# A change to a kernel

A Trainium2 kernel in Tile. Each change is traced through the code before it is run; then its result is given, and at the end why.

## The inputs

From the reference program:

~~~python
kernel_name = 'mk_adaln_d1_jaxref_r8_81eb31'
~~~

The reference program's inputs, by name, type and shape:

~~~text
L0_attn_x: float32 [32, 256, 128]
L0_attn_Wq: float32 [128, 128]
L0_attn_Wk: float32 [128, 128]
L0_attn_Wv: float32 [128, 256]
L0_attn_Wg: float32 [128, 256]
L0_attn_gk_w1: float32 [128, 16]
L0_attn_gk_w2: float32 [16, 128]
L0_attn_gk_b2: float32 [128]
L0_attn_g_norm_w: float32 [64]
L0_attn_Wo: float32 [256, 128]
L0_ffn_norm1_w: float32 [128]
L0_ffn_norm2_w: float32 [128]
L0_ffn_Wq: float32 [128, 128]
L0_ffn_Wdkv: float32 [64, 128]
L0_ffn_Wuk: float32 [128, 64]
L0_ffn_Wuv: float32 [128, 64]
L0_ffn_Wo: float32 [128, 128]
L0_ffn_ln_g: float32 [64]
L0_ffn_ln_b: float32 [64]
L0_ffn_gate_w: float32 [4, 128]
L0_ffn_gate_b: float32 [4]
L0_ffn_W1: float32 [4, 512, 128]
L0_ffn_b1: float32 [4, 512]
L0_ffn_W2: float32 [4, 128, 512]
L0_ffn_b2: float32 [4, 128]
L0_c: float32 [32, 128]
L0_wmod: float32 [128, 768]
~~~

## The kernel

This version passes the check below.

~~~python
from contextlib import ExitStack
import concourse.bass as bass
import concourse.tile as tile
from concourse import mybir
from concourse._compat import with_exitstack
F32 = mybir.dt.float32
BF16 = mybir.dt.bfloat16
AF = mybir.ActivationFunctionType
ALU = mybir.AluOpType
AX = mybir.AxisListType
PSUM = bass.MemoryType.PSUM
P = 128
L = 256
GH, GDK, GDV = 4, 32, 64
CH = 64
AH, AD = 16, 8
NE, FF = 4, 512
FC = FF // P
LAT = 64
NEG = -(2.0 ** 120)
T = 2 * L
NT = T // P
N_PARTS = {"gla": 17, "attention": 33, "moe": 21}
def bc(ap, at, n):
    out = ap.unsqueeze(at)
    shape = list(out.shape)
    shape[at] = n
    return out.to_broadcast(shape)
@with_exitstack
def adaln_block(ctx: ExitStack, tc: tile.TileContext, d, out):
    nc = tc.nc
    x_d = d["x"]
    B = x_d.shape[0]
    NSTEP = B // 2
    const = ctx.enter_context(tc.tile_pool(name="const", bufs=1))
    dram = ctx.enter_context(tc.tile_pool(name="dram", bufs=1, space=bass.MemoryType.DRAM))
    nc.scalar.preload_act_table_set("natural_log_exp_and_others")
    def load(name, shape, eng):
        t = const.tile(list(shape), F32, tag="w_" + name, name="w_" + name)
        eng.dma_start(t, d[name])
        return t
    cs = load("consts", [P, 1924], nc.sync)
    ident = cs[:, 0:128]
    lu16 = cs[:, 128:256]
    su16 = cs[:, 256:384]
    cmask = cs[:, 384:512]
    bd = cs[:, 512:768]
    tri = cs[:, 768:896]
    cosq, sinq = cs[:, 896:1152], cs[:, 1152:1408]
    cosk, sink = cs[:, 1408:1664], cs[:, 1664:1920]
    jm = cs[:, 1920:1924]
    cols = load("cols", [P, 21], nc.scalar)
    gnw, n1w, n2w = cols[:, 0:1], cols[:, 1:2], cols[:, 2:3]
    lng, lnb = cols[0:LAT, 3:4], cols[0:LAT, 4:5]
    b1 = cols[:, 5:21]
    gkb = load("gkb", [1, P], nc.scalar)
    a_wg = load("a_wg", [P, L], nc.scalar)
    a_wkv = load("a_wkv", [P, P + L], nc.scalar)
    a_wq = load("a_wq", [P, P], nc.scalar)
    a_wo = load("a_wo", [P, 2, P], nc.scalar)
    f_wq = load("f_wq", [P, 2, P], nc.scalar)
    f_wd = load("f_wd", [P, LAT], nc.scalar)
    f_wk = load("f_wk", [LAT, 2, P], nc.scalar)
    f_wv = load("f_wv", [LAT, P], nc.scalar)
    f_wo = load("f_wo", [P, P], nc.scalar)
    gw = load("gw", [P, NE], nc.scalar)
    b2 = load("b2", [NE, P], nc.scalar)
    gbb = const.tile([P, NE], F32, name="gbb")
    nc.scalar.dma_start(gbb, d["gb"].partition_broadcast(P))
    eps5 = const.tile([P, 1], F32, name="eps5")
    nc.gpsimd.memset(eps5, 1e-5)
    eps6 = const.tile([P, 1], F32, name="eps6")
    nc.gpsimd.memset(eps6, 1e-6)
    one = const.tile([P, 1], F32, name="one")
    nc.gpsimd.memset(one, 1.0)
    ones_row = const.tile([1, P], F32, name="ones_row")
    nc.gpsimd.memset(ones_row, 1.0)
    pri = const.tile([P, NE], F32, name="pri")
    for e in range(NE):
        nc.gpsimd.memset(pri[:, e : e + 1], float(NE - e))
    identb = const.tile([P, P], BF16, name="identb")
    nc.vector.tensor_copy(identb, ident)
    mask = const.tile([P, 4, P], BF16, name="mask")
    nc.vector.tensor_copy(mask, bc(tri, 1, 4))
    def log_sigmoid(ls, z):
        nc.scalar.activation(ls, z, AF.Abs)
        nc.scalar.activation(ls, ls, AF.Exp, scale=-1.0)
        nc.scalar.activation(ls, ls, AF.Ln, bias=one)
        nc.vector.scalar_tensor_tensor(ls, z, 0.0, ls, ALU.min, ALU.subtract)
    saT = const.tile([P, B], F32, name="saT")
    caT = const.tile([P, B], F32, name="caT")
    w12 = const.tile([P, P], F32, name="w12")
    mod_d = dram.tile([B, 4 * P], F32, name="mod_d")
    with tc.tile_pool(name="setup", bufs=1) as setup, tc.tile_pool(
        name="setup_ps", bufs=1, space=PSUM
    ) as setup_ps:
        def temp(name, shape):
            return setup.tile(list(shape), F32, tag=name, name=name)
        cT, wmod = temp("cT", [P, B]), temp("wmod", [P, 6 * P])
        gk1T, gk2 = temp("gk1T", [16, P]), temp("gk2", [16, P])
        for t, n in ((cT, "cT"), (wmod, "wmod"), (gk1T, "gk1T"), (gk2, "gk2")):
            nc.gpsimd.dma_start(t, d[n])
        w12_ps = setup_ps.tile([P, P], F32, name="w12_ps")
        nc.tensor.matmul(w12_ps, lhsT=gk1T, rhs=gk2, start=True, stop=True)
        nc.vector.tensor_copy(w12, w12_ps)
        csl = temp("csl", [P, B])
        log_sigmoid(csl, cT)
        nc.scalar.activation(csl, csl, AF.Exp)
        scT = temp("scT", [P, B])
        nc.vector.tensor_mul(scT, cT, csl)
        modT_ps = setup_ps.tile([P, 2 * B], F32, name="modT_ps")
        for j in range(2):
            nc.tensor.matmul(
                modT_ps[:, j * B : (j + 1) * B], lhsT=wmod[:, j * P : (j + 1) * P], rhs=scT,
                start=True, stop=True,
            )
        nc.vector.tensor_copy(saT, modT_ps[:, 0:B])
        nc.vector.tensor_scalar(caT, modT_ps[:, B : 2 * B], 1.0, None, ALU.add)
        mod_ps = setup_ps.tile([B, 4 * P], F32, name="mod_ps")
        nc.tensor.matmul(mod_ps, lhsT=scT, rhs=wmod[:, 2 * P : 6 * P], start=True, stop=True)
        mrow = temp("mrow", [B, 4, P])
        for j in (0, 3):
            m = mod_ps[:, j * P : (j + 1) * P]
            mag = temp(f"mag{j}", [B, P])
            nc.scalar.activation(mag, m, AF.Abs)
            sg = temp(f"sg{j}", [B, P])
            nc.vector.tensor_scalar(sg, m, 0.0, 2.0, ALU.is_ge, ALU.mult)
            nc.vector.tensor_scalar(sg, sg, -1.0, None, ALU.add)
            nc.vector.scalar_tensor_tensor(mrow[:, j, :], mag, 0.25, sg, ALU.max, ALU.mult)
        nc.vector.tensor_copy(mrow[:, 1, :], mod_ps[:, P : 2 * P])
        nc.vector.tensor_scalar(mrow[:, 2, :], mod_ps[:, 2 * P : 3 * P], 1.0, None, ALU.add)
        nc.sync.dma_start(mod_d, mrow.rearrange("b k f -> b (k f)"))
    w1 = load("w1", [P, NE, FF], nc.scalar)
    w2 = load("w2", [P, NE, FC, P], nc.scalar)
    io = ctx.enter_context(tc.tile_pool(name="io", bufs=2))
    wk = ctx.enter_context(tc.tile_pool(name="wk", bufs=1))
    pp = ctx.enter_context(tc.tile_pool(name="pp", bufs=5))
    hp = ctx.enter_context(tc.tile_pool(name="hp", bufs=8))
    st = ctx.enter_context(tc.tile_pool(name="st", bufs=4))
    ps_sc = ctx.enter_context(tc.tile_pool(name="ps_sc", bufs=4, space=PSUM))
    ps_ge = ctx.enter_context(tc.tile_pool(name="ps_ge", bufs=4, space=PSUM))
    def ps(name):
        return ps_ge.tile([P, 512], F32, tag="ps", name=name)
    def sc(name):
        return ps_sc.tile([P, 512], F32, tag="sc", name=name)
    def rsqrt(v, n, eps, scale, name):
        r = st.tile([P, n], F32, tag=f"r{n}", name=name)
        nc.scalar.activation(r, v, AF.Ln, bias=eps, scale=scale)
        nc.scalar.activation(r, r, AF.Exp, scale=-0.5)
        return r
    def normalise(dst, src, name):
        s6 = st.tile([P, NT, 6], F32, tag="s6", name=f"s6{name}")
        mv = st.tile([P, NT, 2], F32, tag="mv", name=f"mv{name}")
        for i in range(NT):
            nc.vector.bn_stats(s6[:, i, :], src[:, i, :])
        for i in range(NT):
            nc.vector.bn_aggr(mv[:, i, :], s6[:, i, :])
        r = rsqrt(mv[:, :, 1], NT, eps5, 1.0, f"rs{name}")
        for i in range(NT):
            nc.vector.tensor_scalar(
                dst[:, i, :], src[:, i, :], mv[:, i, 0:1], r[:, i : i + 1], ALU.subtract, ALU.mult
            )
    def rms_normalise(dst, src, name):
        sq = wk.tile([P, NT, P], F32, tag="sq", name=f"sq{name}", bufs=2)
        nc.scalar.activation(sq, src, AF.Square)
        ss = st.tile([P, NT], F32, tag="ss", name=f"ss{name}")
        nc.vector.tensor_reduce(ss, sq, AX.X, ALU.add)
        r = rsqrt(ss, NT, eps6, 1.0 / P, f"rr{name}")
        for i in range(NT):
            nc.vector.tensor_scalar(dst[:, i, :], src[:, i, :], r[:, i : i + 1], None, ALU.mult)
    def transposed(src, name, width=P):
        pt = ps(f"tp{name}")
        for i in range(NT):
            nc.tensor.transpose(pt[0:width, i * P : (i + 1) * P], src[:, i, :], ident)
        return pt
    state = {}
    def fetch(s):
        xt = io.tile([P, NT, P], F32, tag="x", name=f"x{s}")
        nc.sync.dma_start(
            xt.rearrange("p (b i) f -> p b i f", b=2),
            x_d[2 * s : 2 * s + 2].rearrange("b (i p) f -> p b i f", p=P),
        )
        mod = io.tile([P, 2, 4, P], F32, tag="mod", name=f"mod{s}", bufs=4)
        nc.sync.dma_start(
            mod.rearrange("p b k f -> p b (k f)"), mod_d[2 * s : 2 * s + 2].partition_broadcast(P)
        )
        state[s] = {"x": xt, "mod": mod}
    def gla(s):
        xt, mod = state[s]["x"], state[s]["mod"]
        xh = wk.tile([P, NT, P], F32, tag="xn", name=f"xh{s}", bufs=2)
        normalise(xh, xt, f"a{s}")
        yield
        pt = transposed(xh, f"a{s}")
        hT = wk.tile([P, T], F32, tag="hT", name=f"hT{s}")
        for b in range(2):
            g = 2 * s + b
            nc.vector.tensor_scalar(
                hT[:, b * L : (b + 1) * L], pt[:, b * L : (b + 1) * L],
                caT[:, g : g + 1], saT[:, g : g + 1], ALU.mult, ALU.add,
            )
        yield
        z = ps(f"z{s}")
        nc.tensor.matmul(z, lhsT=ones_row, rhs=bc(gkb, 1, NT), start=True, stop=False)
        for i in range(NT):
            nc.tensor.matmul(
                z[:, i * P : (i + 1) * P], lhsT=hT[:, i * P : (i + 1) * P], rhs=w12,
                start=False, stop=(i == NT - 1),
            )
        ls = wk.tile([P, 512], F32, tag="ls", name=f"ls{s}")
        log_sigmoid(ls, z)
        yield
        sig = wk.tile([P, 2, 512], F32, tag="sig", name=f"sig{s}")
        for b in range(2):
            g_ps = ps(f"g{s}_{b}")
            for i in range(2):
                t0 = b * L + i * P
                nc.tensor.matmul(
                    g_ps[:, i * L : (i + 1) * L], lhsT=hT[:, t0 : t0 + P], rhs=a_wg,
                    start=True, stop=True,
                )
            log_sigmoid(sig[:, b, :], g_ps)
            nc.scalar.activation(sig[:, b, :], sig[:, b, :], AF.Exp)
            nc.vector.tensor_mul(sig[:, b, :], g_ps, sig[:, b, :])
            yield
        kv = wk.tile([P, NT, P + L], F32, tag="kv", name=f"kv{s}")
        for i in range(NT):
            kv_ps = ps(f"kv{s}_{i}")
            nc.tensor.matmul(
                kv_ps[:, 0 : P + L], lhsT=hT[:, i * P : (i + 1) * P], rhs=a_wkv,
                start=True, stop=True,
            )
            nc.scalar.copy(kv[:, i, :], kv_ps[:, 0 : P + L])
            if i % 2:
                yield
        rev = ps(f"rev{s}")
        nc.tensor.matmul(rev, lhsT=su16, rhs=ls, start=True, stop=True)
        bT = ps(f"bT{s}")
        for i in range(NT):
            nc.tensor.matmul(
                bT[:, i * P : (i + 1) * P], lhsT=ls[:, i * P : (i + 1) * P], rhs=lu16,
                start=True, stop=True,
            )
        kh = wk.tile([P, NT, P], F32, tag="kh", name=f"kh{s}")
        nc.scalar.activation(kh.rearrange("p i f -> p (i f)"), rev, AF.Exp)
        nc.gpsimd.tensor_mul(kh, kv[:, :, 0:P], kh)
        eb = wk.tile([P, T], F32, tag="eb", name=f"eb{s}")
        nc.scalar.activation(eb, bT, AF.Exp)
        kg = wk.tile([P, T], F32, tag="kg", name=f"kg{s}")
        nc.scalar.activation(kg, bT, AF.Exp, scale=-1.0)
        yield
        qT = ps(f"qT{s}")
        nc.tensor.matmul(qT, lhsT=a_wq, rhs=hT, start=True, stop=True)
        kT = ps(f"kT{s}")
        nc.tensor.matmul(kT, lhsT=a_wkv[:, 0:P], rhs=hT, start=True, stop=True)
        qg = wk.tile([P, T], F32, tag="qg", name=f"qg{s}")
        nc.vector.scalar_tensor_tensor(qg, qT, GDK ** -0.5, eb, ALU.mult, ALU.mult)
        nc.vector.tensor_mul(kg, kT, kg)
        yield
        hst = wk.tile([P, 3, 2, L], F32, tag="hst", name=f"hst{s}")
        for c in range(3):
            r0 = (c % 2) * CH
            u = ps(f"u{s}_{c}")
            for b in range(2):
                i = 2 * b + c // 2
                nc.tensor.matmul(
                    u[:, b * L : (b + 1) * L], lhsT=kh[r0 : r0 + CH, i, :],
                    rhs=kv[r0 : r0 + CH, i, P : P + L], start=True, stop=True,
                )
            if c == 0:
                nc.scalar.copy(hst[:, 0].rearrange("p b f -> p (b f)"), u)
            else:
                for b in range(2):
                    last = b * L + c * CH + CH - 1
                    nc.vector.scalar_tensor_tensor(
                        hst[:, c, b, :], hst[:, c - 1, b, :], eb[:, last : last + 1],
                        u[:, b * L : (b + 1) * L], ALU.mult, ALU.add,
                    )
            nc.gpsimd.tensor_mul(hst[:, c], hst[:, c], bc(bd, 1, 2))
        yield
        am = wk.tile([P, GH, NT, P], F32, tag="am", name=f"am{s}")
        a_ps = [sc(f"a{s}_{h}") for h in range(GH)]
        for i in range(NT):
            for h in range(GH):
                nc.tensor.matmul(
                    a_ps[h][:, i * P : (i + 1) * P],
                    lhsT=kg[h * GDK : (h + 1) * GDK, i * P : (i + 1) * P],
                    rhs=qg[h * GDK : (h + 1) * GDK, i * P : (i + 1) * P],
                    start=True, stop=True,
                )
        for h in range(GH):
            nc.vector.tensor_mul(
                am[:, h], a_ps[h].rearrange("p (i t) -> p i t", i=NT), bc(cmask, 1, NT)
            )
        yield
        ss = st.tile([P, 16], F32, tag="oss", name=f"oss{s}")
        op = []
        for b in range(2):
            o = ps(f"o{s}_{b}")
            for i in range(2):
                n = 2 * b + i
                for h in range(GH):
                    nc.tensor.matmul(
                        o[:, i * L + h * GDV : i * L + (h + 1) * GDV],
                        lhsT=am[:, h, n, :], rhs=kv[:, n, P + h * GDV : P + (h + 1) * GDV],
                        start=(i == 0 and h == 0), stop=False,
                    )
                for c in range(2 * i, 2 * i + 2):
                    if c == 0:
                        continue
                    r0 = (c % 2) * CH
                    nc.tensor.matmul(
                        o[r0 : r0 + CH, i * L : (i + 1) * L],
                        lhsT=qg[:, b * L + c * CH : b * L + (c + 1) * CH], rhs=hst[:, c - 1, b, :],
                        start=False, stop=(i == 1),
                    )
            osq = wk.tile([P, 512], F32, tag="sq", name=f"osq{s}_{b}", bufs=2)
            nc.scalar.activation(osq, o, AF.Square)
            nc.vector.tensor_reduce(
                ss[:, b * 8 : (b + 1) * 8], osq.rearrange("p (g e) -> p g e", e=GDV), AX.X, ALU.add
            )
            op.append(o)
            yield
        r = rsqrt(ss, 16, eps5, 1.0 / GDV, f"ro{s}")
        osb = wk.tile([P, 2, 512], F32, tag="osb", name=f"osb{s}")
        for b in range(2):
            nc.vector.tensor_mul(
                osb[:, b].rearrange("p (g e) -> p g e", e=GDV),
                op[b].rearrange("p (g e) -> p g e", e=GDV),
                bc(r[:, b * 8 : (b + 1) * 8], 2, GDV),
            )
            nc.gpsimd.tensor_mul(osb[:, b], osb[:, b], sig[:, b])
        yield
        oT = wk.tile([P, 2, 2, L], F32, tag="oT", name=f"oT{s}")
        for b in range(2):
            t_ps = ps(f"ot{s}_{b}")
            for c in range(2):
                for i in range(2):
                    nc.tensor.transpose(
                        t_ps[:, c * L + i * P : c * L + (i + 1) * P],
                        osb[:, b, i * L + c * P : i * L + (c + 1) * P], ident,
                    )
            nc.scalar.activation(oT[:, b].rearrange("p c t -> p (c t)"), t_ps, AF.Copy, scale=gnw)
            yield
        w_ps = ps(f"wo{s}")
        for b in range(2):
            for i in range(2):
                for c in range(2):
                    n = 2 * b + i
                    nc.tensor.matmul(
                        w_ps[:, n * P : (n + 1) * P], lhsT=oT[:, b, c, i * P : (i + 1) * P],
                        rhs=a_wo[:, c, :], start=(c == 0), stop=(c == 1),
                    )
        x1 = wk.tile([P, NT, P], F32, tag="x1", name=f"x1{s}", bufs=3)
        for b in range(2):
            nc.vector.tensor_mul(
                x1[:, 2 * b : 2 * b + 2, :],
                w_ps[:, b * L : (b + 1) * L].rearrange("p (i f) -> p i f", i=2),
                bc(mod[:, b, 0, :], 1, 2),
            )
        nc.gpsimd.tensor_add(x1, x1, xt)
        state[s]["x1"] = x1
    def attention(s):
        x1, mod = state[s]["x1"], state[s]["mod"]
        h2 = wk.tile([P, NT, P], F32, tag="h2", name=f"h2{s}")
        normalise(h2, x1, f"b{s}")
        h2v = h2.rearrange("p (b i) f -> p b i f", b=2)
        nc.gpsimd.tensor_mul(h2v, h2v, bc(mod[:, :, 2, :], 2, 2))
        nc.gpsimd.tensor_add(h2v, h2v, bc(mod[:, :, 1, :], 2, 2))
        yield
        xn = wk.tile([P, NT, P], F32, tag="xn", name=f"xn{s}", bufs=2)
        rms_normalise(xn, h2, f"b{s}")
        yield
        pt = transposed(xn, f"b{s}")
        xnT = wk.tile([P, T], F32, tag="xnT", name=f"xnT{s}")
        nc.scalar.activation(xnT, pt, AF.Copy, scale=n1w)
        yield
        def rotary(w, rhs, cos, sin, name, dst):
            parts = []
            for j, tab in enumerate((cos, sin)):
                r_ps = ps(f"{name}{j}")
                nc.tensor.matmul(r_ps, lhsT=w[:, j, :], rhs=rhs, start=True, stop=True)
                t = wk.tile([P, 2, L], F32, tag=f"rot{j}", name=f"rot{name}{j}")
                nc.vector.tensor_mul(t, r_ps.rearrange("p (b t) -> p b t", b=2), bc(tab, 1, 2))
                parts.append(t.rearrange("p b t -> p (b t)"))
            nc.gpsimd.tensor_add(dst, parts[0], parts[1])
        l_ps = ps(f"lat{s}")
        for i in range(NT):
            nc.tensor.matmul(
                l_ps[:, i * LAT : (i + 1) * LAT], lhsT=xnT[:, i * P : (i + 1) * P], rhs=f_wd,
                start=True, stop=True,
            )
        lat = wk.tile([P, NT, LAT], F32, tag="lat", name=f"latn{s}")
        normalise(lat, l_ps[:, 0 : NT * LAT].rearrange("p (i f) -> p i f", i=NT), f"l{s}")
        yield
        qT = wk.tile([P, T], F32, tag="aqT", name=f"aqT{s}")
        rotary(f_wq, xnT, cosq, sinq, f"q{s}_", qT)
        yield
        pt = transposed(lat, f"l{s}", LAT)
        latT = wk.tile([LAT, T], F32, tag="latT", name=f"latT{s}")
        nc.vector.tensor_scalar(latT, pt[0:LAT, :], lng, lnb, ALU.mult, ALU.add)
        yield
        kT = wk.tile([P, T], F32, tag="akT", name=f"akT{s}")
        rotary(f_wk, latT, cosk, sink, f"k{s}_", kT)
        km = wk.tile([P, 4, T], F32, tag="km", name=f"km{s}")
        for j in range(4):
            nc.vector.tensor_scalar(km[:, j, :], kT, jm[:, j : j + 1], None, ALU.mult)
        v_ps = ps(f"v{s}")
        for i in range(NT):
            nc.tensor.matmul(
                v_ps[:, i * P : (i + 1) * P], lhsT=latT[:, i * P : (i + 1) * P], rhs=f_wv,
                start=True, stop=True,
            )
        va = wk.tile([P, NT * AH, AD + 1], F32, tag="va", name=f"va{s}")
        nc.gpsimd.memset(va[:, :, AD : AD + 1], 1.0)
        nc.scalar.copy(va[:, :, 0:AD], v_ps.rearrange("p (n e) -> p n e", e=AD))
        att = wk.tile([P, NT, P], F32, tag="att", name=f"att{s}")
        yield
        sets = []
        for b in range(2):
            sets += [(b, 0, 0, 4), (b, 1, 0, 2), (b, 1, 2, 2)]
        def scores(b, qb, j0, per):
            n_k, t0 = qb + 1, b * L
            banks = [sc(f"s{s}_{b}{qb}{j0}_{g}") for g in range(4)]
            for j in range(per):
                for g in range(4):
                    nc.tensor.matmul(
                        banks[g][:, j * n_k * P : (j + 1) * n_k * P],
                        lhsT=qT[g * 32 : g * 32 + 32, t0 + qb * P : t0 + (qb + 1) * P],
                        rhs=km[g * 32 : g * 32 + 32, j0 + j, t0 : t0 + n_k * P],
                        start=(j == 0), stop=False,
                    )
            for g in range(4):
                last = banks[g].rearrange("p (a c k) -> p a c k", a=per, c=n_k)[:, :, qb, :]
                nc.tensor.matmul(last, lhsT=identb, rhs=mask[:, 0:per, :], start=False, stop=True)
            return banks
        def exps(banks, b, qb, j0, per):
            probs, w = [], (qb + 1) * P
            for g in range(4):
                name = f"{s}_{b}{qb}{j0}_{g}"
                nm = st.tile([P, per], F32, tag=f"nm{per}", name=f"nm{name}")
                nc.vector.tensor_reduce(
                    nm, banks[g].rearrange("p (a k) -> p a k", a=per), AX.X, ALU.max, negate=True
                )
                pe = pp.tile([P, 512], F32, tag="pe", name=f"pe{name}", bufs=9)
                for j in range(per):
                    nc.scalar.activation(
                        pe[:, j * w : (j + 1) * w], banks[g][:, j * w : (j + 1) * w], AF.Exp,
                        bias=nm[:, j : j + 1],
                    )
                probs.append(pe)
            return probs
        def turned(pe, name, on_vector):
            t_ps = ps(f"pt{name}")
            for k in range(4):
                nc.tensor.transpose(
                    t_ps[:, k * P : (k + 1) * P], pe[:, k * P : (k + 1) * P], ident
                )
            pT = pp.tile([P, 512], F32, tag="pT", name=f"pT{name}")
            if on_vector:
                nc.vector.tensor_copy(pT, t_ps)
            else:
                nc.scalar.copy(pT, t_ps)
            return pT
        def values(pTs, b, qb, j0, per):
            n_k = qb + 1
            o = ps(f"ao{s}_{b}{qb}{j0}")
            for g in range(4):
                for j in range(per):
                    hd, at = g * 4 + j0 + j, (g * per + j) * (AD + 1)
                    for k in range(n_k):
                        w = j * n_k + k
                        nc.tensor.matmul(
                            o[:, at : at + AD + 1], lhsT=pTs[g][:, w * P : (w + 1) * P],
                            rhs=va[:, (2 * b + k) * AH + hd, :],
                            start=(k == 0), stop=(k == n_k - 1),
                        )
            ov = o[:, 0 : 4 * per * (AD + 1)].rearrange("p (n e) -> p n e", e=AD + 1)
            rs = st.tile([P, 4 * per], F32, tag=f"rsum{per}", name=f"rsum{s}_{b}{qb}{j0}")
            nc.vector.reciprocal(rs, ov[:, :, AD])
            ov = ov.rearrange("p (g j) e -> p g j e", j=per)
            rs = rs.rearrange("p (g j) -> p g j", j=per)
            dst = att[:, 2 * b + qb, :].rearrange("p (g j e) -> p g j e", g=4, e=AD)
            nc.vector.tensor_mul(dst[:, :, j0 : j0 + per, :], ov[:, :, :, 0:AD], bc(rs, 3, AD))
        ahead = probs = exps(scores(*sets[0]), *sets[0])
        yield
        for n, cur in enumerate(sets):
            nxt = sets[n + 1] if n + 1 < len(sets) else None
            if nxt:
                ahead = exps(scores(*nxt), *nxt)
                yield
            pTs = []
            for g in range(4):
                pTs.append(turned(probs[g], f"{s}_{n}_{g}", g % 2))
                if g % 2:
                    yield
            values(pTs, *cur)
            probs = ahead
            yield
        pt = transposed(att, f"c{s}")
        attT = wk.tile([P, T], F32, tag="attT", name=f"attT{s}")
        nc.scalar.copy(attT, pt)
        yield
        w_ps = ps(f"fo{s}")
        for i in range(NT):
            nc.tensor.matmul(
                w_ps[:, i * P : (i + 1) * P], lhsT=attT[:, i * P : (i + 1) * P], rhs=f_wo,
                start=True, stop=True,
            )
        x3 = wk.tile([P, NT, P], F32, tag="x3", name=f"x3{s}", bufs=2)
        nc.vector.tensor_add(x3, w_ps.rearrange("p (i f) -> p i f", i=NT), h2)
        state[s]["x3"] = x3
    def moe(s):
        x1, mod, x3 = (state[s][k] for k in ("x1", "mod", "x3"))
        xn = wk.tile([P, NT, P], F32, tag="xn", name=f"xm{s}", bufs=2)
        rms_normalise(xn, x3, f"d{s}")
        yield
        pt = transposed(xn, f"d{s}")
        xT = wk.tile([P, T], F32, tag="xmT", name=f"xmT{s}")
        nc.scalar.activation(xT, pt, AF.Copy, scale=n2w)
        yield
        g_ps = ps(f"gate{s}")
        for i in range(NT):
            nc.tensor.matmul(
                g_ps[:, i * NE : (i + 1) * NE], lhsT=xT[:, i * P : (i + 1) * P], rhs=gw,
                start=True, stop=True,
            )
        lg = st.tile([P, NT, NE], F32, tag="lg", name=f"lg{s}")
        nc.vector.tensor_add(
            lg, g_ps[:, 0 : NT * NE].rearrange("p (i e) -> p i e", i=NT), bc(gbb, 1, NT)
        )
        mx = st.tile([P, NT], F32, tag="mx", name=f"mx{s}")
        nc.vector.tensor_reduce(mx, lg, AX.X, ALU.max)
        nc.vector.tensor_tensor(lg, lg, bc(mx, 2, NE), ALU.is_equal)
        nc.vector.tensor_mul(lg, lg, bc(pri, 1, NT))
        nc.vector.tensor_reduce(mx, lg, AX.X, ALU.max)
        oh = st.tile([P, NT, NE], F32, tag="oh", name=f"oh{s}")
        nc.vector.tensor_tensor(oh, lg, bc(mx, 2, NE), ALU.is_equal)
        acc = wk.tile([P, NT, P], F32, tag="acc", name=f"acc{s}")
        yield
        hidden = {}
        for e in range(NE + 1):
            if e < NE:
                hidden[e] = []
                for c in range(FC):
                    n = e * FC + c
                    h_ps = ps(f"h{s}_{n}")
                    nc.tensor.matmul(
                        h_ps, lhsT=w1[:, e, c * P : (c + 1) * P], rhs=xT, start=True, stop=True
                    )
                    ht = hp.tile([P, T], F32, tag="ht", name=f"ht{s}_{n}")
                    if n % 2:
                        nc.scalar.activation(ht, h_ps, AF.Relu, bias=b1[:, n : n + 1])
                    else:
                        nc.vector.tensor_scalar(
                            ht, h_ps, b1[:, n : n + 1], 0.0, ALU.add, ALU.max
                        )
                    hidden[e].append(ht)
                    if c % 2:
                        yield
            if e == 0:
                pt = transposed(oh, f"e{s}", NE)
                ohT = wk.tile([NE, T], F32, tag="ohT", name=f"ohT{s}")
                nc.vector.tensor_copy(ohT, pt[0:NE, :])
                yield
                b_ps = ps(f"b2{s}")
                for i in range(NT):
                    nc.tensor.matmul(
                        b_ps[:, i * P : (i + 1) * P], lhsT=ohT[:, i * P : (i + 1) * P], rhs=b2,
                        start=True, stop=True,
                    )
                nc.vector.tensor_add(acc, b_ps.rearrange("p (i f) -> p i f", i=NT), x3)
                continue
            hts = hidden.pop(e - 1)
            y = ps(f"y{s}_{e}")
            for i in range(NT):
                for c in range(FC):
                    nc.tensor.matmul(
                        y[:, i * P : (i + 1) * P], lhsT=hts[c][:, i * P : (i + 1) * P],
                        rhs=w2[:, e - 1, c, :], start=(c == 0), stop=(c == FC - 1),
                    )
                if i % 2:
                    yield
            for i in range(NT):
                nc.vector.scalar_tensor_tensor(
                    acc[:, i, :], y[:, i * P : (i + 1) * P], oh[:, i, e - 1 : e], acc[:, i, :],
                    ALU.mult, ALU.add,
                )
        accv = acc.rearrange("p (b i) f -> p b i f", b=2)
        nc.gpsimd.tensor_mul(accv, accv, bc(mod[:, :, 3, :], 2, 2))
        res = io.tile([P, NT, P], F32, tag="res", name=f"res{s}")
        nc.gpsimd.tensor_add(res, acc, x1)
        nc.sync.dma_start(
            out[2 * s : 2 * s + 2].rearrange("b (i p) f -> p b i f", p=P),
            res.rearrange("p (b i) f -> p b i f", b=2),
        )
        del state[s]
    order = []
    for s in range(NSTEP):
        order.append((s - 2.0, fetch, s, None))
        for part, start in ((gla, s - 1.3), (attention, float(s)), (moe, s + 1.35)):
            n, run = N_PARTS[part.__name__], part(s)
            order += [(start + i / n, part, s, run) for i in range(n)]
    order.sort(key=lambda x: x[0])
    for _, part, s, run in order:
        if run is None:
            part(s)
        else:
            next(run, None)
def _constants():
    import numpy as np
    a = np.arange(P)
    same = (a[:, None] // CH) == (a[None, :] // CH)
    upto = same & (a[:, None] <= a[None, :])
    after = same & (a[:, None] > a[None, :])
    bd = (a[:, None] // GDK) == (np.arange(L)[None, :] // GDV)
    tri = np.where(a[None, :] <= a[:, None], 0.0, NEG)
    half = AD // 2
    freq = (1.0 / np.float32(10000.0) ** (np.arange(half, dtype=np.float32) / np.float32(half)))
    ang = np.arange(L, dtype=np.float32)[None, :] * freq.astype(np.float32)[a % half][:, None]
    cos, sin = np.cos(ang.astype(np.float64)), np.sin(ang.astype(np.float64))
    sin = np.where((a % AD < half)[:, None], -sin, sin)
    sc = AD ** -0.5
    jm = (a[:, None] // AD) % 4 == np.arange(4)[None, :]
    parts = [np.eye(P), upto / 16.0, after / 16.0, upto, bd, tri, cos * sc, sin * sc, cos, sin, jm]
    return np.ascontiguousarray(np.concatenate(parts, axis=1).astype(np.float32))
def kernel(**inputs):
    import numpy as np
    import concourse.bacc as bacc
    from concourse.bass_utils import run_bass_kernel_spmd as run
    w = {k[3:]: np.asarray(v) for k, v in inputs.items()}
    swap = np.arange(P).reshape(AH, 2, AD // 2)[:, ::-1].reshape(P)
    def col(v):
        c = np.zeros((P, 1), v.dtype)
        c[: v.size, 0] = v
        return c
    wq, wk = w["ffn_Wq"], w["ffn_Wuk"]
    arrays = {
        "x": w["attn_x"],
        "cT": w["c"].T,
        "wmod": w["wmod"],
        "consts": _constants(),
        "cols": np.concatenate(
            [
                col(np.concatenate([w["attn_g_norm_w"]] * 2)), col(w["ffn_norm1_w"]),
                col(w["ffn_norm2_w"]), col(w["ffn_ln_g"]), col(w["ffn_ln_b"]),
                w["ffn_b1"].reshape(NE * FF // P, P).T,
            ],
            axis=1,
        ),
        "a_wq": w["attn_Wq"],
        "a_wkv": np.concatenate([w["attn_Wk"], w["attn_Wv"]], axis=1),
        "a_wg": w["attn_Wg"],
        "gk1T": w["attn_gk_w1"].T,
        "gk2": w["attn_gk_w2"],
        "gkb": w["attn_gk_b2"][None, :],
        "a_wo": w["attn_Wo"].reshape(2, P, P).transpose(1, 0, 2),
        "f_wq": np.stack([wq.T, wq[swap].T], axis=1),
        "f_wd": w["ffn_Wdkv"].T,
        "f_wk": np.stack([wk.T, wk[swap].T], axis=1),
        "f_wv": w["ffn_Wuv"].T,
        "f_wo": w["ffn_Wo"].T,
        "gw": w["ffn_gate_w"].T,
        "gb": w["ffn_gate_b"],
        "b2": w["ffn_b2"],
        "w1": w["ffn_W1"].transpose(2, 0, 1),
        "w2": w["ffn_W2"].reshape(NE, P, FF // P, P).transpose(3, 0, 2, 1),
    }
    arrays = {f"in_{k}": np.ascontiguousarray(v) for k, v in arrays.items()}
    nc = bacc.Bacc("TRN2", target_bir_lowering=False, num_devices=1)
    aps = {
        k[3:]: nc.dram_tensor(k, v.shape, mybir.dt.from_np(v.dtype), kind="ExternalInput").ap()
        for k, v in arrays.items()
    }
    shape = w["attn_x"].shape
    out = nc.dram_tensor("out_0", shape, F32, kind="ExternalOutput").ap()
    with tile.TileContext(nc) as tc:
        adaln_block(tc, aps, out)
    r = run(nc, [arrays], core_ids=[0])
    return r.results[0]["out_0"]
~~~

## The check

Each version is built for the chip and then run in the instruction-level simulator with its race detector on. The run must end, and the outputs must be finite and agree with the reference within bounds. A version can fail by a data race, a semaphore race, a deadlock, NaN or inf, wrong values, a read of memory that it has not written, or a refusal by the build. The simulator fills memory that was never written with NaN and refuses most reads of bytes that still belong to an earlier tile. Tile gives a tile its slot at its first write; tiles of one tag take their slots in the order in which the code first writes them, while other ready work may be reordered; a deadlock over slots is found when the kernel is built. The race detector takes semaphore waits and drains, with what follows from them, as order. Queue order serves between TensorE's matmuls and transposes, except in the row-tile case below; on another engine it does not order a compute instruction's write after an earlier compute instruction's read, whatever the distance. It also counts as data races, when nothing orders them, two engines on one PSUM bank and 32-partition quadrant, reads included; two matmuls from different row tiles of one tiling mode into one bank and quadrant; and two Pool instructions in which different Q7 cores both read or both write the same 16 partitions, the cores being counted from each operand's start partition. A wait on an engine's compute instruction covers its earlier compute instructions. Most reads of SBUF or PSUM bytes last written under another tensor's name are refused, padding included.

## Change 1, to the kernel above

~~~diff
--- before.py
+++ after.py
@@ -20,7 +20,7 @@
 NEG = -(2.0 ** 120)
 T = 2 * L
 NT = T // P
-N_PARTS = {"gla": 17, "attention": 33, "moe": 21}
+N_PARTS = {"gla": 17, "attention": 24, "moe": 21}
 def bc(ap, at, n):
     out = ap.unsqueeze(at)
     shape = list(out.shape)
@@ -39,7 +39,7 @@
         t = const.tile(list(shape), F32, tag="w_" + name, name="w_" + name)
         eng.dma_start(t, d[name])
         return t
-    cs = load("consts", [P, 1924], nc.sync)
+    cs = load("consts", [P, 2056], nc.sync)
     ident = cs[:, 0:128]
     lu16 = cs[:, 128:256]
     su16 = cs[:, 256:384]
@@ -49,6 +49,8 @@
     cosq, sinq = cs[:, 896:1152], cs[:, 1152:1408]
     cosk, sink = cs[:, 1408:1664], cs[:, 1664:1920]
     jm = cs[:, 1920:1924]
+    triT = cs[:, 1924:2052]
+    selc = cs[:, 2052:2056]
     cols = load("cols", [P, 21], nc.scalar)
     gnw, n1w, n2w = cols[:, 0:1], cols[:, 1:2], cols[:, 2:3]
     lng, lnb = cols[0:LAT, 3:4], cols[0:LAT, 4:5]
@@ -62,7 +64,7 @@
     f_wd = load("f_wd", [P, LAT], nc.scalar)
     f_wk = load("f_wk", [LAT, 2, P], nc.scalar)
     f_wv = load("f_wv", [LAT, P], nc.scalar)
-    f_wo = load("f_wo", [P, P], nc.scalar)
+    f_wo = load("f_wo", [P, 2, P], nc.scalar)
     gw = load("gw", [P, NE], nc.scalar)
     b2 = load("b2", [NE, P], nc.scalar)
     gbb = const.tile([P, NE], F32, name="gbb")
@@ -80,8 +82,22 @@
         nc.gpsimd.memset(pri[:, e : e + 1], float(NE - e))
     identb = const.tile([P, P], BF16, name="identb")
     nc.vector.tensor_copy(identb, ident)
-    mask = const.tile([P, 4, P], BF16, name="mask")
-    nc.vector.tensor_copy(mask, bc(tri, 1, 4))
+    mask = const.tile([P, P], BF16, name="mask")
+    nc.vector.tensor_copy(mask, tri)
+    maskT = const.tile([P, P], BF16, name="maskT")
+    nc.vector.tensor_copy(maskT, triT)
+    sel = const.tile([P, 4, P], BF16, name="sel")
+    nc.vector.tensor_copy(sel, bc(selc, 2, P))
+    nmx = [const.tile([P, 2, 4, 32], BF16, name=f"nmx{b}") for b in range(2)]
+    for t in nmx:
+        nc.gpsimd.memset(t, 0.0)
+    vm = const.tile([P, NT, AH, 32], F32, name="vm")
+    nc.gpsimd.memset(vm, 0.0)
+    vm_pairs = vm.rearrange("p n (h i) c -> p (n h) (i c)", i=2)
+    nc.gpsimd.memset(vm_pairs[:, :, 2 * AD + 1 : 2 * AD + 2], 1.0)
+    nc.gpsimd.memset(vm_pairs[:, :, 32 + AD : 32 + AD + 1], 1.0)
+    vm_values = vm_pairs[:, :, AD + 1 : AD + 47].rearrange("p n (i c) -> p n i c", c=23)
+    vm_values = vm_values[:, :, :, 0:AD]
     def log_sigmoid(ls, z):
         nc.scalar.activation(ls, z, AF.Abs)
         nc.scalar.activation(ls, ls, AF.Exp, scale=-1.0)
@@ -180,13 +196,17 @@
             xt.rearrange("p (b i) f -> p b i f", b=2),
             x_d[2 * s : 2 * s + 2].rearrange("b (i p) f -> p b i f", p=P),
         )
-        mod = io.tile([P, 2, 4, P], F32, tag="mod", name=f"mod{s}", bufs=4)
+        state[s] = {"x": xt}
+    def fetch_mod(s, name, k, n):
+        mod = io.tile([P, 2, n, P], F32, tag=f"mod_{name}", name=f"mod_{name}{s}")
         nc.sync.dma_start(
-            mod.rearrange("p b k f -> p b (k f)"), mod_d[2 * s : 2 * s + 2].partition_broadcast(P)
+            mod.rearrange("p b k f -> p b (k f)"),
+            mod_d[2 * s : 2 * s + 2, k * P : (k + n) * P].partition_broadcast(P),
         )
-        state[s] = {"x": xt, "mod": mod}
+        return mod
     def gla(s):
-        xt, mod = state[s]["x"], state[s]["mod"]
+        xt = state[s]["x"]
+        ga = fetch_mod(s, "a", 0, 1)
         xh = wk.tile([P, NT, P], F32, tag="xn", name=f"xh{s}", bufs=2)
         normalise(xh, xt, f"a{s}")
         yield
@@ -355,17 +375,18 @@
             nc.vector.tensor_mul(
                 x1[:, 2 * b : 2 * b + 2, :],
                 w_ps[:, b * L : (b + 1) * L].rearrange("p (i f) -> p i f", i=2),
-                bc(mod[:, b, 0, :], 1, 2),
+                bc(ga[:, b, 0, :], 1, 2),
             )
         nc.gpsimd.tensor_add(x1, x1, xt)
         state[s]["x1"] = x1
     def attention(s):
-        x1, mod = state[s]["x1"], state[s]["mod"]
+        x1 = state[s]["x1"]
+        mod = fetch_mod(s, "b", 1, 2)
         h2 = wk.tile([P, NT, P], F32, tag="h2", name=f"h2{s}")
         normalise(h2, x1, f"b{s}")
         h2v = h2.rearrange("p (b i) f -> p b i f", b=2)
-        nc.gpsimd.tensor_mul(h2v, h2v, bc(mod[:, :, 2, :], 2, 2))
-        nc.gpsimd.tensor_add(h2v, h2v, bc(mod[:, :, 1, :], 2, 2))
+        nc.gpsimd.tensor_mul(h2v, h2v, bc(mod[:, :, 1, :], 2, 2))
+        nc.gpsimd.tensor_add(h2v, h2v, bc(mod[:, :, 0, :], 2, 2))
         yield
         xn = wk.tile([P, NT, P], F32, tag="xn", name=f"xn{s}", bufs=2)
         rms_normalise(xn, h2, f"b{s}")
@@ -394,6 +415,9 @@
         yield
         qT = wk.tile([P, T], F32, tag="aqT", name=f"aqT{s}")
         rotary(f_wq, xnT, cosq, sinq, f"q{s}_", qT)
+        qm = wk.tile([P, 4, T], F32, tag="qm", name=f"qm{s}")
+        for j in range(4):
+            nc.vector.tensor_scalar(qm[:, j, :], qT, jm[:, j : j + 1], None, ALU.mult)
         yield
         pt = transposed(lat, f"l{s}", LAT)
         latT = wk.tile([LAT, T], F32, tag="latT", name=f"latT{s}")
@@ -410,107 +434,147 @@
                 v_ps[:, i * P : (i + 1) * P], lhsT=latT[:, i * P : (i + 1) * P], rhs=f_wv,
                 start=True, stop=True,
             )
-        va = wk.tile([P, NT * AH, AD + 1], F32, tag="va", name=f"va{s}")
-        nc.gpsimd.memset(va[:, :, AD : AD + 1], 1.0)
-        nc.scalar.copy(va[:, :, 0:AD], v_ps.rearrange("p (n e) -> p n e", e=AD))
-        att = wk.tile([P, NT, P], F32, tag="att", name=f"att{s}")
-        yield
-        sets = []
-        for b in range(2):
-            sets += [(b, 0, 0, 4), (b, 1, 0, 2), (b, 1, 2, 2)]
-        def scores(b, qb, j0, per):
+        nc.scalar.copy(vm_values, v_ps.rearrange("p (n i e) -> p n i e", i=2, e=AD))
+        attT = wk.tile([P, 2, T], F32, tag="attT", name=f"attT{s}")
+        yield
+        def masked_scores(b, qb, j0, per):
             n_k, t0 = qb + 1, b * L
             banks = [sc(f"s{s}_{b}{qb}{j0}_{g}") for g in range(4)]
+            for g in range(4):
+                last = banks[g].rearrange("p (a c k) -> p a c k", a=per, c=n_k)[:, :, qb, :]
+                nc.tensor.matmul(
+                    last, lhsT=identb, rhs=bc(mask, 1, per), start=True, stop=False,
+                    skip_group_check=True,
+                )
+            for g in range(4):
+                nc.tensor.matmul(
+                    banks[g],
+                    lhsT=qT[g * 32 : g * 32 + 32, t0 + qb * P : t0 + (qb + 1) * P],
+                    rhs=km[g * 32 : g * 32 + 32, j0 : j0 + per, t0 : t0 + n_k * P],
+                    start=False, stop=True, skip_group_check=True,
+                )
+            for g in range(4):
+                nc.vector.tensor_reduce(
+                    nm[b][:, qb, g, j0 : j0 + per], banks[g].rearrange("p (a k) -> p a k", a=per),
+                    AX.X, ALU.max, negate=True,
+                )
+        def turned_maxima(b):
+            nx = nmx[b]
+            nc.vector.tensor_copy(nx[:, :, :, 0:4], nm[b])
+            nc.vector.tensor_tensor(nx[:, :, :, 4:8], nm[b], nx[:, :, :, 0:4], ALU.subtract)
+            t_ps = ps_ge.tile([P, 1024], BF16, tag="ps", name=f"nt{s}_{b}")
+            for qb in range(2):
+                nc.tensor.transpose(
+                    t_ps[:, qb * P : (qb + 1) * P], nx[:, qb].rearrange("p g r -> p (g r)"), identb
+                )
+            nmT = wk.tile([P, L], BF16, tag="nmT", name=f"nmT{s}_{b}", bufs=2)
+            nc.vector.tensor_copy(nmT, t_ps[:, 0:L])
+            return nmT
+        def probabilities(b, nmT, kb, j0):
+            per, q0 = (2, 0) if kb == 0 else (4, P)
+            t0, nq = b * L, L - q0
+            banks = [sc(f"t{s}_{b}{kb}{j0}_{g}") for g in range(4)]
+            for g in range(4):
+                first = banks[g].rearrange("p (a q) -> p a q", a=per)[:, :, 0:P]
+                nc.tensor.matmul(
+                    first, lhsT=identb, rhs=bc(maskT, 1, per), start=True, stop=False,
+                    skip_group_check=True,
+                )
             for j in range(per):
                 for g in range(4):
+                    r = slice(g * 32, g * 32 + 8)
                     nc.tensor.matmul(
-                        banks[g][:, j * n_k * P : (j + 1) * n_k * P],
-                        lhsT=qT[g * 32 : g * 32 + 32, t0 + qb * P : t0 + (qb + 1) * P],
-                        rhs=km[g * 32 : g * 32 + 32, j0 + j, t0 : t0 + n_k * P],
-                        start=(j == 0), stop=False,
+                        banks[g][:, j * nq : (j + 1) * nq], lhsT=sel[r, j0 + j, :],
+                        rhs=nmT[r, q0:L], start=False, stop=False, skip_group_check=True,
                     )
             for g in range(4):
-                last = banks[g].rearrange("p (a c k) -> p a c k", a=per, c=n_k)[:, :, qb, :]
-                nc.tensor.matmul(last, lhsT=identb, rhs=mask[:, 0:per, :], start=False, stop=True)
-            return banks
-        def exps(banks, b, qb, j0, per):
-            probs, w = [], (qb + 1) * P
+                r = slice(g * 32, g * 32 + 32)
+                nc.tensor.matmul(
+                    banks[g], lhsT=kT[r, t0 + kb * P : t0 + (kb + 1) * P],
+                    rhs=qm[r, j0 : j0 + per, t0 + q0 : t0 + L],
+                    start=False, stop=True, skip_group_check=True,
+                )
+            out = []
             for g in range(4):
-                name = f"{s}_{b}{qb}{j0}_{g}"
-                nm = st.tile([P, per], F32, tag=f"nm{per}", name=f"nm{name}")
-                nc.vector.tensor_reduce(
-                    nm, banks[g].rearrange("p (a k) -> p a k", a=per), AX.X, ALU.max, negate=True
-                )
-                pe = pp.tile([P, 512], F32, tag="pe", name=f"pe{name}", bufs=9)
-                for j in range(per):
-                    nc.scalar.activation(
-                        pe[:, j * w : (j + 1) * w], banks[g][:, j * w : (j + 1) * w], AF.Exp,
-                        bias=nm[:, j : j + 1],
-                    )
-                probs.append(pe)
-            return probs
-        def turned(pe, name, on_vector):
-            t_ps = ps(f"pt{name}")
-            for k in range(4):
-                nc.tensor.transpose(
-                    t_ps[:, k * P : (k + 1) * P], pe[:, k * P : (k + 1) * P], ident
-                )
-            pT = pp.tile([P, 512], F32, tag="pT", name=f"pT{name}")
-            if on_vector:
-                nc.vector.tensor_copy(pT, t_ps)
-            else:
-                nc.scalar.copy(pT, t_ps)
-            return pT
-        def values(pTs, b, qb, j0, per):
-            n_k = qb + 1
-            o = ps(f"ao{s}_{b}{qb}{j0}")
-            for g in range(4):
-                for j in range(per):
-                    hd, at = g * 4 + j0 + j, (g * per + j) * (AD + 1)
-                    for k in range(n_k):
-                        w = j * n_k + k
+                pT = pp.tile([P, 512], F32, tag="pT", name=f"pT{s}_{b}{kb}{j0}_{g}", bufs=12)
+                nc.scalar.activation(pT, banks[g], AF.Exp)
+                out.append(pT)
+            return out
+        def values(b, h, o, pair, later):
+            for kb in range(2):
+                for i in range(2):
+                    for g in range(4):
+                        hd = 4 * g + 2 * h + i
+                        if kb == 0:
+                            rhs, q0 = pair[g][:, i * L : (i + 1) * L], 0
+                        else:
+                            rhs, q0 = later[g][:, (2 * h + i) * P : (2 * h + i + 1) * P], P
                         nc.tensor.matmul(
-                            o[:, at : at + AD + 1], lhsT=pTs[g][:, w * P : (w + 1) * P],
-                            rhs=va[:, (2 * b + k) * AH + hd, :],
-                            start=(k == 0), stop=(k == n_k - 1),
+                            o[32 * g : 32 * g + 32, h * L + q0 : (h + 1) * L],
+                            lhsT=vm[:, 2 * b + kb, hd, :], rhs=rhs,
+                            start=(h == 0 and kb == 0 and i == 0),
+                            stop=(h == 1 and kb == 1 and i == 1), skip_group_check=True,
                         )
-            ov = o[:, 0 : 4 * per * (AD + 1)].rearrange("p (n e) -> p n e", e=AD + 1)
-            rs = st.tile([P, 4 * per], F32, tag=f"rsum{per}", name=f"rsum{s}_{b}{qb}{j0}")
-            nc.vector.reciprocal(rs, ov[:, :, AD])
-            ov = ov.rearrange("p (g j) e -> p g j e", j=per)
-            rs = rs.rearrange("p (g j) -> p g j", j=per)
-            dst = att[:, 2 * b + qb, :].rearrange("p (g j e) -> p g j e", g=4, e=AD)
-            nc.vector.tensor_mul(dst[:, :, j0 : j0 + per, :], ov[:, :, :, 0:AD], bc(rs, 3, AD))
-        ahead = probs = exps(scores(*sets[0]), *sets[0])
-        yield
-        for n, cur in enumerate(sets):
-            nxt = sets[n + 1] if n + 1 < len(sets) else None
-            if nxt:
-                ahead = exps(scores(*nxt), *nxt)
-                yield
-            pTs = []
-            for g in range(4):
-                pTs.append(turned(probs[g], f"{s}_{n}_{g}", g % 2))
-                if g % 2:
-                    yield
-            values(pTs, *cur)
-            probs = ahead
+        def divided(b, o):
+            sums = wk.tile([P, 512], F32, tag="sums", name=f"sums{s}_{b}")
+            nc.vector.stream_shuffle(sums, o, [8] * 9 + [17] * 9 + [8] * 14)
+            nc.vector.reciprocal(sums, sums)
+            nc.vector.tensor_mul(
+                attT[:, :, b * L : (b + 1) * L], o.rearrange("p (h q) -> p h q", h=2),
+                sums.rearrange("p (h q) -> p h q", h=2),
+            )
+        nm = [
+            st.tile([P, 2, 4, 4], F32, tag=f"nm{b}", name=f"nm{s}_{b}", bufs=2) for b in range(2)
+        ]
+        sets = [(0, 0, 4), (1, 0, 2), (1, 2, 2)]
+        for x in sets:
+            masked_scores(0, *x)
             yield
-        pt = transposed(att, f"c{s}")
-        attT = wk.tile([P, T], F32, tag="attT", name=f"attT{s}")
-        nc.scalar.copy(attT, pt)
+        nmT = turned_maxima(0)
+        masked_scores(1, *sets[0])
+        yield
+        later = probabilities(0, nmT, 1, 0)
+        yield
+        masked_scores(1, *sets[1])
+        yield
+        pair = probabilities(0, nmT, 0, 0)
+        yield
+        masked_scores(1, *sets[2])
+        yield
+        nmT1 = turned_maxima(1)
+        pair1 = probabilities(0, nmT, 0, 2)
+        yield
+        o = ps(f"ao{s}_0")
+        values(0, 0, o, pair, later)
+        yield
+        later1 = probabilities(1, nmT1, 1, 0)
+        yield
+        values(0, 1, o, pair1, later)
+        divided(0, o)
+        yield
+        pair = probabilities(1, nmT1, 0, 0)
+        yield
+        pair1 = probabilities(1, nmT1, 0, 2)
+        yield
+        o = ps(f"ao{s}_1")
+        values(1, 0, o, pair, later1)
+        yield
+        values(1, 1, o, pair1, later1)
+        divided(1, o)
         yield
         w_ps = ps(f"fo{s}")
         for i in range(NT):
-            nc.tensor.matmul(
-                w_ps[:, i * P : (i + 1) * P], lhsT=attT[:, i * P : (i + 1) * P], rhs=f_wo,
-                start=True, stop=True,
-            )
+            for h in range(2):
+                nc.tensor.matmul(
+                    w_ps[:, i * P : (i + 1) * P], lhsT=attT[:, h, i * P : (i + 1) * P],
+                    rhs=f_wo[:, h, :], start=(h == 0), stop=(h == 1),
+                )
         x3 = wk.tile([P, NT, P], F32, tag="x3", name=f"x3{s}", bufs=2)
         nc.vector.tensor_add(x3, w_ps.rearrange("p (i f) -> p i f", i=NT), h2)
         state[s]["x3"] = x3
     def moe(s):
-        x1, mod, x3 = (state[s][k] for k in ("x1", "mod", "x3"))
+        x1, x3 = (state[s][k] for k in ("x1", "x3"))
+        gb = fetch_mod(s, "g", 3, 1)
         xn = wk.tile([P, NT, P], F32, tag="xn", name=f"xm{s}", bufs=2)
         rms_normalise(xn, x3, f"d{s}")
         yield
@@ -586,7 +650,7 @@
                     ALU.mult, ALU.add,
                 )
         accv = acc.rearrange("p (b i) f -> p b i f", b=2)
-        nc.gpsimd.tensor_mul(accv, accv, bc(mod[:, :, 3, :], 2, 2))
+        nc.gpsimd.tensor_mul(accv, accv, bc(gb[:, :, 0, :], 2, 2))
         res = io.tile([P, NT, P], F32, tag="res", name=f"res{s}")
         nc.gpsimd.tensor_add(res, acc, x1)
         nc.sync.dma_start(
@@ -620,8 +684,11 @@
     cos, sin = np.cos(ang.astype(np.float64)), np.sin(ang.astype(np.float64))
     sin = np.where((a % AD < half)[:, None], -sin, sin)
     sc = AD ** -0.5
+    triT = tri.T
+    sel = (a[:, None] % 4 == np.arange(4)[None, :]) & (a[:, None] % 32 < 8)
     jm = (a[:, None] // AD) % 4 == np.arange(4)[None, :]
-    parts = [np.eye(P), upto / 16.0, after / 16.0, upto, bd, tri, cos * sc, sin * sc, cos, sin, jm]
+    parts = [np.eye(P), upto / 16.0, after / 16.0, upto, bd, tri, cos * sc, sin * sc, cos, sin, jm,
+             triT, sel]
     return np.ascontiguousarray(np.concatenate(parts, axis=1).astype(np.float32))
 def kernel(**inputs):
     import numpy as np
@@ -634,6 +701,10 @@
         c[: v.size, 0] = v
         return c
     wq, wk = w["ffn_Wq"], w["ffn_Wuk"]
+    padded_wo = np.zeros((P, 2, P), w["ffn_Wo"].dtype)
+    for hd in range(AH):
+        r = 32 * (hd // 4) + (AD + 1) * (1 - hd % 2)
+        padded_wo[r : r + AD, hd % 4 // 2] = w["ffn_Wo"].T[hd * AD : (hd + 1) * AD]
     arrays = {
         "x": w["attn_x"],
         "cT": w["c"].T,
@@ -658,7 +729,7 @@
         "f_wd": w["ffn_Wdkv"].T,
         "f_wk": np.stack([wk.T, wk[swap].T], axis=1),
         "f_wv": w["ffn_Wuv"].T,
-        "f_wo": w["ffn_Wo"].T,
+        "f_wo": padded_wo,
         "gw": w["ffn_gate_w"].T,
         "gb": w["ffn_gate_b"],
         "b2": w["ffn_b2"],
~~~

### Trace

1. The hunks in the diff's order.
- `N_PARTS` for attention becomes 24.
- `consts` grows to 2056 columns, with `triT` and `selc`.
- `f_wo` becomes `[P, 2, P]`.
- `mask` shrinks, and const tiles `maskT`, `sel`, `nmx0`, `nmx1` and `vm` appear.
- `mod` (4 slots) is split into tags `mod_a`, `mod_b` and `mod_g` (2 slots each).
- `qm` is new.
- Attention now takes row maxima, turns them, and forms transposed probabilities in `pT` (12 slots).
- `values` writes column tiles of one bank, and `divided` uses `sums`.
- `att`, `va`, `pe` and the old `nm`/`rsum` tags go, and `attT` doubles.
- The host adds `triT`, `sel` and `padded_wo`.

2. Constants. 1924 + 128 + 4 = 2056, matching the slices. `triT[k,q] = tri[q,k]`, which is the mask for keys on partitions. `sel` picks rows j and j+4 of each 32-row group. Those rows hold the high and low bf16 parts of the negated maximum, so the shift is nearly exact, and any remainder is common to numerator and sum.

3. `vm` layout. Pair columns 9..54 are split by c=23. Head i=0 gets columns 9..16 and its one at 17; head i=1 gets 32..39, which are its own columns 0..7, and its one at 40, its column 8. The rest stays zero from `memset(vm, 0.0)`. `padded_wo` uses offset 9 for even heads and 0 for odd, with plane `hd % 4 // 2`. The maps agree.

4. Are scores added to an unstarted region? For qb=1 the mask matmul with `start=True` covers only columns 128..255 and 384..511, but clears the bits of the whole bank. The score matmul then overwrites columns with clear bits and adds to the masked ones, by the written-bits rule in the Trainium skill's PSUM page. For kb=0, the first `sel` matmul sets columns 128..255 and the `kT` matmul adds. The values come out right.

5. Do different row tiles meet in one bank? `banks[g]` receives K=128 from `identb`, K=8 at row 32g, and K=32 at row 32g. Within the 32-row mode only row tile g writes it. In `values`, K is 128 throughout, and g selects the output quadrant. The first matmul of each g starts its own quadrant; h=1 finds clear bits at columns 256..511 and overwrites. No conflict here.

6. Unwritten reads. `nm[b]` is filled by qb=0, j 0..3, then qb=1, j 0..1 and 2..3, before `turned_maxima`. `nx` columns 8..31 are zeroed. `t_ps[:, 0:L]` is written by two bf16 transposes of 128 even columns. The shuffle mask has 9 + 9 + 14 = 32 entries and reads rows 8 and 17, both positive sums, so rows 18..31 divide zero by a positive number.

7. Operand legality. `stream_shuffle` and `tensor_mul` each take one PSUM input on VectorE. GpSimd touches only SBUF in the new lines. `vm_values` has three free dimensions. The bf16 `t_ps` of 1024 columns is 2048 bytes, one bank.

8. Slot order. Could `pT` lock? `later`, `pair` and `pair1` fill 12; `later1` needs `pair`, freed by `values(0, 0, ...)`, which stands earlier. The pool of 4 `ps` banks can hold two gla `o`, one `ao` and one `y` across yields; `ao` is freed by `values(0, 1, ...)` and `divided`, which need no further `ps` tile, and `y` likewise. No cycle appears.

9. Space: does the growth fit? Bytes per partition, tiles rounded to 32.
- Const, loads before `vm`: consts 8224, cols 96, gkb 512, a_wg 1024, a_wkv 1536, a_wq 512, a_wo 1024, f_wq 1024, f_wd 256, f_wk 1024, f_wv 512, f_wo 1024, gw 32, b2 512, gbb 32, three scalars 96, ones_row 512, pri 32, identb 256: 18240.
- Const, new and rest: mask 256, maskT 256, sel 1024, nmx 1024, vm 8192, w12 512, w1 and w2 16384, saT and caT at least 64: 27712. Const in all is at least 45952.
- io: x 4096, res 4096, three mod tags 2048 + 4096 + 2048: 16384.

10. The remaining pools.
- wk for gla: xn 4096, hT 2048, ls 2048, sig 4096, kv 6144, kh, eb, kg and qg 8192, hst 6144, am 8192, sq 4096, osb 4096, oT 4096, x1 6144: 59392.
- wk for attention: h2 2048, xnT 2048, rot0 and rot1 4096, lat 1024, aqT 2048, qm 8192, latT 2048, akT 2048, km 8192, attT 4096, nmT 1024, sums 2048, x3 4096: 43008.
- wk for moe: xmT, acc and ohT 6144. wk in all is 108544.
- pp: 12 × 2048 = 24576. hp: 16384.
- st: nine older tags, 480 × 4 = 1920, and nm 512: 2432.
- Sum: 45952 + 16384 + 108544 + 24576 + 16384 + 2432 = 214272, at least.

11. The limit. The Trainium skill's SBUF page gives 224 KiB less 16 KiB of descriptor scratch, about 208 KiB, which is 212992 bytes. The sum exceeds it by 1280. Could rounding account for that? Dropping the padding on the small tiles saves only a few hundred bytes. Could the setup pool's space help? It is already counted as zero, because it closes before `io` opens.

12. Cross-check with the passing version. Const 35184, io 24576, wk 99584, pp 28672, hp 16384, st about 2560: 206960, below 212992. So the same count admits the old kernel and rejects the new one. Splitting `mod` saves 8192 and dropping `pe` saves 18432, but `vm`, `qm` and seven more `pT` slots cost 30720.

13. Weighing. Arithmetic, masks, bank use and slot order all close. The one fault found is the space total, met while the pools are laid out, before anything runs. The margin is small and the limit is given as approximate, so some doubt stays. The forecast is that the build refuses the kernel for lack of SBUF.

Verdict before the run: the build refuses it (chance of passing: 30 in 100).

### Result

The version was refused by the build.

~~~text
ValueError: Not enough space for pool "st" with 2.375 kb per partition, max_allocated=0 in MemoryType.SB. There was 0.78125 kb per partition left
  Pool allocated at kernel.py:155
  line 748, in kernel: adaln_block(tc, aps, out)
~~~

## Trying a fix

Step 11 found this fault. The message gives `st` 2.375 kb, step 10's 2432 bytes, with 0.78125 kb left: 1632 bytes short. A repair must free that much; `sums` can take the slot of `rot0`, also 2048 bytes and idle by then, leaving all buffer counts alone.

~~~diff
--- before.py
+++ after.py
@@ -517,5 +517,5 @@
                         )
         def divided(b, o):
-            sums = wk.tile([P, 512], F32, tag="sums", name=f"sums{s}_{b}")
+            sums = wk.tile([P, 512], F32, tag="rot0", name=f"sums{s}_{b}")
             nc.vector.stream_shuffle(sums, o, [8] * 9 + [17] * 9 + [8] * 14)
             nc.vector.reciprocal(sums, sums)
~~~

Dropping the tag `sums` frees 2048 bytes, so 2848 are left for the 2432 of `st`. Both `rot0` tiles of a step are last read by the `tensor_add` in `rotary`, before `divided`, and the next attention begins after both `sums` tiles, so no slot cycle arises. The shuffle writes the whole slot before it is read. The remaining risk is a fault in the transposed attention that the refusal hid, which has not run yet. Chance of passing: 77 in 100.

The patched version passed the check.

The run confirms that the pools now fit and that the transposed attention, which the refusal had kept from running, passes the check. It was not run on a chip. The patch cures the fault for the check and adds little order: the `sums` tiles and the rotation's `rot0` tiles now wait for each other's release in one slot. No part of the change is given up.

## Why change 1 failed

The deciding rule is the message's: a pool must fit in what the earlier pools leave. The Trainium skill's SBUF page gives about 208 KiB usable per partition, which agrees in size. Before the change the same pools fitted, because `vm` and `qm` did not exist and `pT` had five slots; dropping `pe` and splitting `mod` did not pay for all that was added.

On a chip. The build refuses this version, so no program exists and nothing reaches a chip.

The trace in hindsight. Steps 9 to 11 decided it, and the cause is the real one.

Step 11, "exceeds it by 1280": by the message the shortfall is 1632. Of the other 352 bytes, `saT` and `caT` explain 192, since B is 32 and they take 256 bytes, not 64; and 208 KiB was an approximate limit.

Step 12, "Const 35184" and "206960": with `consts` padded from 7696 to 7712 and `saT` and `caT` at 256 bytes, these are 35392 and 207168.

The result settles the doubt over the small margin. The masks, bank use and slot order of steps 3 to 8 were not run in the refused version; the patched version, which keeps those lines except for the tag of `sums`, passes.

To carry over. To carry over, in full: when a change adds tiles, enlarges them or deepens a tag's `bufs`, add up the SBUF pools that are open together, in padded bytes per partition, against the usable SBUF, since the build refuses any pool that does not fit in what the earlier pools leave, here for a shortfall of under 2 KiB.
